# A change to a kernel

A Trainium2 kernel in raw Bass. Each change is traced through the code before it is run; then its result is given, and at the end why.

## The inputs

From the reference program:

~~~python
kernel_name = 'mk_flamingo_gated_d4_seqx_r8_0c566b'
~~~

The reference program's inputs, by name, type and shape:

~~~text
x: float32 [4, 512, 128]
ctx_1024: float32 [4, 32, 128]
mask_1x1xSxS2_ik0: int32 [1, 1, 512, 32]
g_xattn: float32 [4]
g_ffn: float32 [4]
L0_xattn_Wq: float32 [128, 128]
L0_xattn_bq: float32 [128]
L0_xattn_Aq: float32 [8, 128]
L0_xattn_Bq: float32 [128, 8]
L0_xattn_Wk: float32 [128, 128]
L0_xattn_bk: float32 [128]
L0_xattn_Ak: float32 [8, 128]
L0_xattn_Bk: float32 [128, 8]
L0_xattn_Wv: float32 [128, 128]
L0_xattn_bv: float32 [128]
L0_xattn_Av: float32 [8, 128]
L0_xattn_Bv: float32 [128, 8]
L0_xattn_Wo: float32 [128, 128]
L0_xattn_bo: float32 [128]
L0_xattn_Ao: float32 [8, 128]
L0_xattn_Bo: float32 [128, 8]
L0_ffn_gate_w: float32 [32, 128]
L0_ffn_gate_bias: float32 [32]
L0_ffn_expert_gate: float32 [32, 64, 128]
L0_ffn_expert_up: float32 [32, 64, 128]
L0_ffn_expert_down: float32 [32, 128, 64]
L0_ffn_shared_gate: float32 [128, 128]
L0_ffn_shared_up: float32 [128, 128]
L0_ffn_shared_down: float32 [128, 128]
L1_xattn_Wq: float32 [128, 128]
L1_xattn_bq: float32 [128]
L1_xattn_Wk: float32 [128, 128]
L1_xattn_bk: float32 [128]
L1_xattn_Wv: float32 [128, 128]
L1_xattn_bv: float32 [128]
L1_xattn_Wo: float32 [128, 128]
L1_xattn_bo: float32 [128]
L1_ffn_router_w: float32 [8, 128]
L1_ffn_w_fc: float32 [8, 128, 512]
L1_ffn_b_fc: float32 [8, 512]
L1_ffn_w_proj: float32 [8, 512, 128]
L1_ffn_b_proj: float32 [8, 128]
L2_xattn_weight: float32 [128, 128]
L2_xattn_kp_w: float32 [128, 128]
L2_xattn_kp_b: float32 [128]
L2_ffn_gate_w: bfloat16 [32, 128]
L2_ffn_bias: float32 [32]
L2_ffn_W1: bfloat16 [32, 128, 64]
L2_ffn_W3: bfloat16 [32, 128, 64]
L2_ffn_W2: bfloat16 [32, 64, 128]
L2_ffn_sw1: bfloat16 [64, 128]
L2_ffn_sw3: bfloat16 [64, 128]
L2_ffn_sw2: bfloat16 [128, 64]
L3_xattn_Wk: float32 [128, 128]
L3_xattn_Wv: float32 [128, 128]
L3_xattn_bv: float32 [128]
L3_xattn_Wq: float32 [128, 128]
L3_xattn_bq: float32 [128]
L3_xattn_Wo: float32 [128, 128]
L3_xattn_bo: float32 [128]
L3_ffn_router_w: float32 [128, 16]
L3_ffn_expert_bias: float32 [16]
L3_ffn_shared_w1: float32 [1, 128, 512]
L3_ffn_shared_w2: float32 [1, 128, 512]
L3_ffn_shared_w3: float32 [1, 512, 128]
L3_ffn_routed_w1: float32 [16, 128, 128]
L3_ffn_routed_w2: float32 [16, 128, 128]
L3_ffn_routed_w3: float32 [16, 128, 128]
~~~

## The kernel

This version passes the check below. Parts that the changes do not touch are left out, as marked.

~~~python
from contextlib import ExitStack
import concourse.bass as bass
import numpy as np
from concourse import mybir
F32 = mybir.dt.float32
F32R = mybir.dt.float32r
BF16 = mybir.dt.bfloat16
I32 = mybir.dt.int32
ALU = mybir.AluOpType
ACT = mybir.ActivationFunctionType
AX = mybir.AxisListType.X
B, S, D = 4, 512, 128
TB = S // 128
# ... lines 14 to 23 left out
NC = [r + s for r, s in zip(ROUTED, SHARED)]
CB = [B * sum(NC[:l]) for l in range(5)]
# ... lines 26 to 28 left out
FWD_RE_E, FWD_IM_E, FWD_RE_O, FWD_IM_O, W_IM_E, W_RE_E2, INV_RE_E, INV_IM_E, INV_RE_O, INV_IM_O = 0, 2, 4, 6, 8, 9, 10, 12, 14, 16
N_DFT = 18
C_ALL = C_DFT + N_DFT * 128
def constants():
# ... lines 33 to 42 left out
    for blk in range(2):
        n = (i + 128 * blk)[:, None]
        even, odd = 2 * np.pi * n * (2 * h) / 512, 2 * np.pi * n * (2 * h + 1) / 512
# ... lines 46 to 60 left out
    def link(self, ins):
        self.n += 1
        ins.then_inc(self.sem, 1)
        self.eng.wait_ge(self.sem, self.n)
def build(nc, a, out, stages=8):
    with ExitStack() as ctx:
        def sb(name, shape, dt=F32):
            return ctx.enter_context(nc.sbuf_tensor(name, shape, dt))
        def sem(name):
            return ctx.enter_context(nc.semaphore(name))
        psum = ctx.enter_context(nc.psum_tensor("psum", [128, 8, 512], F32))
        bank = [psum[:, i, :] for i in range(8)]
        G, U, W, ACC, T = bank[0:2], bank[2:4], bank[4:6], bank[6], bank[7]
# ... lines 74 to 76 left out
        dft = const[:, C_DFT:].rearrange("p (m h) -> p m h", m=N_DFT)
# ... lines 78 to 87 left out
        xn = sb("xn", [128, B * TB, D])
        xt = sb("xt", [128, 2, S])
# ... lines 90 to 96 left out
        hb = sb("hb", [128, 4, 512])
# ... lines 98 to 100 left out
        wk = sb("wk", [128, 6, 512])
        g_all = sb("g_all", [128, 8])
        tg = sb("tg", [128, 8])
# ... lines 104 to 114 left out
        kmod = sb("kmod", [128, B])
        ctx_mean = sb("ctx_mean", [128, B])
        w2conv = sb("w2conv", [128, 128])
# ... lines 118 to 127 left out
        tgn = sb("tgn", [128, 1])
# ... lines 129 to 166 left out
        v1 = xn[:, 2 * TB:, :].rearrange("p (a k) d -> p a (k d)", a=2)
        w3t = wk[:, 5, 0:384].rearrange("p (m d) -> p m d", m=3)
        ctxt = hb[:, 0, 0:128]
        kv3 = hb[:, 1, 0:256].rearrange("p (m c) -> p m c", m=2)
        ctx_nat = hb[:, 2, 0:128]
# ... lines 172 to 178 stand in the diff
        brow = xn[0:9, 13, :]
        small_bf = xn[:, 14:16, :].rearrange("p a b -> p (a b)").bitcast(BF16)
        sw_bf = small_bf[:, 0:384].rearrange("p (m d) -> p m d", m=3)
        gw2_bf = small_bf[0:32, 384:512]
        bproj = wk[0:24, 5, 384:512]
# ... lines 184 to 190 left out
        def cols4(t):
            return t[:, :].rearrange("p (k c) -> p k c", k=4)
# ... lines 193 to 236 left out
        def quad(r):
            if r < NQ0 - 1:
                return QL0[r][1], QL0[r][2], 0
            if r == NQ0 - 1:
# ... lines 241 to 249 stand in the diff
        def x_num(s, b):
            return UPDATES.index((s, b)) + 1
# ... lines 252 to 258 stand in the diff
            l = max(n for n in range(4) if CB[n] <= k)
            on_dve = min(max(k + 1 - CB[1], 0), B * NC[1]) // 4
            if low_on(l, (k - CB[l]) % NC[l]) == "dve":
# ... lines 262 to 270 left out
        NORM_AT, OUT_AT, XN_AT, ADD_AT, XHI_AT, XLO_AT, SCORE_AT = 0, 2, 3, 3, 5, 6, 8
        ROUTE_AT = [(8, 9, 10, 11, 12, 13, 13), (16, 16, 16, 17, 18, 19, 20), (8, 8, 8, 9, 10, 11, 12), (8, 8, 8, 9, 10, 11, 12)]
        COUNT_AT = 10
        WEIGH_AT = [14, 21, 14, 13]
# ... lines 275 to 286 stand in the diff
        def split_round(l, b, c):
            if l == 3 or c % 4 != 1 or c > 14:
# ... lines 289 to 293 left out
        def _(sp):
# ... lines 295 to 305 left out
            for r in range(NQ):
                if r == QBASE[2]:
                    sp.wait_ge(q["x_done"], x_num(2, 3))
                    sp.dma_start(dft, a["consts"][:, C_DFT:].rearrange("p (m h) -> p m h", m=N_DFT)).then_inc(d_dft, 16)
# ... lines 310 to 358 left out
        def _(pool):
# ... lines 360 to 372 left out
            def rsqrt(s, b):
                pool.wait_ge(q["veps_set"], norm_num(s, b))
                pool.tensor_tensor(rstd[:, :], veps[:, :], neghalf[:, :], ALU.pow).then_inc(q["rstd_set"], 1)
# ... lines 376 to 409 left out
            def router_exp(b, k):
                pool.wait_ge(q["rsm_sub"], b + 1)
# ... lines 412 to 414 left out
            def count2(b):
                pool.wait_ge(q["m_done"], b + 1)
                m_ = selm[:, :, 0:32]
                if b >= 1:
                    pool.tensor_copy(run[:, 0, :], run[:, TB, :]).then_inc(q["pool"], 1)
                for t in range(TB):
                    if b or t:
                        pool.wait_ge(q["pool"], 5 * b + t)
                    pool.tensor_tensor(run[:, t + 1, :], run[:, t, :], m_[:, t, :], ALU.add).then_inc(q["pool"], 1)
                pool.wait_ge(q["pool"], 5 * b + TB)
                pool.tensor_copy(run_bf[:, :, :], run[:, 0:TB, :]).then_inc(q["cum_need"], 1)
            def prob1(i):
                pool.wait_ge(q["s_rec"], i + 1)
                p = wk[:, i % 4, :].rearrange("p (h t) -> p h t", h=HEADS)
                pool.tensor_tensor(p, p, sm1[:, i % 2, :].unsqueeze(2).broadcast_to([128, HEADS, KEYS]),
                                   ALU.mult).then_inc(q["s_prob"], 1)
            for s in range(stages):
                l = s // 2
                if s == 2:
                    pool.wait_ge(q["x_done"], 8)
                    kbd(0)
                    vbd(0)
                    for i in range(16):
# ... lines 438 to 443 left out
                        if k == 2 and b + 1 < B:
                            vbd(b + 1)
# ... lines 446 to 463 stand in the diff
                    pool.tensor_copy(wa_hi[:, 48:51, :], sw_t[:, :, :]).then_inc(q["shared2"], 1)
                for b in range(B):
                    for c in range(NC[l]):
# ... lines 467 to 469 left out
                        if n is not None:
                            if c == NORM_AT:
                                rsqrt(6, n)
                            if c == ADD3_AT:
# ... lines 474 to 487 stand in the diff
        @block.scalar
        def _(act):
# ... lines 490 to 494 left out
            act.activation(tg[:, :], g_all[:, :], ACT.Tanh).then_inc(q["act"], 1)
            act.wait_ge(q["prep_sb"], 9)
            act.activation(rw_hi[:, :], rw[:, :], ACT.Copy).then_inc(q["prep_act"], 1)
            def weights0(r):
                act.wait_ge(q["l0w_ps"], r + 1)
                slot, n, _ = quad(r)
                act.activation(wa_hi[:, slot:slot + n, :], cols4(T)[:, 0:n, :], ACT.Copy).then_inc(q["l0w_hi"], 1)
            def xf(s, b):
                act.wait_ge(q["xt_ps"], tnum(s, b))
                act.activation(xt[:, 0 if s == 2 else b % 2, :], T[:, :], ACT.Copy).then_inc(q["T_free"], 1)
            def softmax_exp(l, b):
# ... lines 506 to 508 left out
                act.activation(wk[:, 2 + b % 2, 0:n], wk[:, b % 2, 0:n], ACT.Exp).then_inc(q["s_exp"], 1)
            def prob_t(l, b):
# ... lines 511 to 513 left out
                act.activation(wk[0:KEYS, 4 + b % 2, :], T[0:KEYS, :], ACT.Copy).then_inc(q["T_free"], 1)
            def exp1(i):
                act.wait_ge(q["s_sub"], i + 1)
                act.activation(wk[:, i % 4, :], wk[:, i % 4, :], ACT.Exp).then_inc(q["s_exp"], 1)
            def prob_t1(i):
# ... lines 519 to 521 left out
                act.activation(wk[:, 4 + i % 2, :], W[i % 2][:, :], ACT.Copy).then_inc(q["p_sb"], 1)
# ... lines 523 to 532 left out
            def pre_x(l, b):
                s = 2 * l + 1
                act.wait_ge(q["xt_ps"], tnum(s, b))
                act.activation(xt_hi[:, b % 2, :], T[:, :], ACT.Copy).then_inc(q["xhi_done"], 1)
            def pre_score(l, b):
                act.wait_ge(q["logits_ps"], fnum(l, b))
                E = N_EXP[l]
                src = T[:, 0:TB * E].rearrange("p (k e) -> p k e", k=TB)
                if l == 1:
                    act.wait_ge(q["rsm_sub"], b + 1)
                    act.activation(rt[:, :, 0:E], rt[:, :, 0:E], ACT.Exp).then_inc(q["score_done"], 1)
                    return
                act.activation(rt[:, :, 0:E], src, ACT.Tanh, scale=0.5).then_inc(q["score_done"], 1)
            def pre_comb(l, b):
                rows = 3 * N_EXP[l]
                act.wait_ge(q["combt_ps"], fnum(l, b))
                act.activation(comb_t[0:rows, b % 2, :], T[:, :].bitcast(BF16)[0:rows, 0:S], ACT.Copy).then_inc(q["combt_done"], 1)
# ... lines 550 to 577 left out
            def project_out(b, j):
# ... lines 579 to 585 left out
                ins.then_inc(q["T_free"], 1)
# ... lines 587 to 597 left out
            for s in range(stages):
                l = s // 2
                if s == 0:
# ... lines 601 to 604 left out
                    for i in range(16):
# ... lines 606 to 614 left out
                                project_out(i // 4 + 1, i % 4 - 1)
                        if stages > 1:
                            if i == 13:
# ... lines 618 to 624 stand in the diff
                    value1(0)
                    exp1(0)
                    for i in range(16):
# ... lines 628 to 637 left out
                                value1(b + 1)
                        if stages > 3:
                            if i == 12:
# ... lines 641 to 653 stand in the diff
                            if c == OUT_AT and b >= 1:
                                out_t(l, b - 1)
                            k = b * NC[l] + c
# ... lines 657 to 673 left out
                            elif b + 1 < B:
                                if c == XHI_AT:
                                    pre_x(l, b + 1)
                                if c == SCORE_AT and l != 1:
                                    pre_score(l, b + 1)
                                if c == COMBT_AT[l]:
# ... lines 680 to 686 stand in the diff
                                i = spectrum_at(c, 4)
                                if i is not None:
                                    act.wait_ge(q["w_ps"], i + 1)
                                    act.activation(wk[:, i, :], T[:, :], ACT.Copy).then_inc(q["w_sb"], 1)
                                    act.wait_ge(q["w_sb"], i + 1)
                                    act.sem_inc(q["T_free"], 1)
# ... lines 693 to 698 left out
        def _(pe):
            t_uses = [0]
            def use_t():
                if t_uses[0]:
                    pe.wait_ge(q["T_free"], t_uses[0])
                t_uses[0] += 1
            def mm(o, l, r, start, stop):
                return pe.matmul(o, l, r, start=start, stop=stop, skip_group_check=True)
# ... lines 707 to 764 left out
            def xt_in(s, b):
                pe.wait_ge(q["ln_done"], norm_num(s, b))
                use_t()
                for k in range(TB):
                    last = pe.transpose(T[:, 128 * k:128 * k + 128], xn[:, xn_rows(s, b) + k, :], ident)
                last.then_inc(q["xt_ps"], 1)
# ... lines 771 to 778 left out
            def probs_t(b):
                pe.wait_ge(q["s_prob"], softmax_num(3, b) + 1)
                use_t()
                for k in range(TB):
                    last = pe.transpose(T[0:KEYS, 128 * k:128 * k + 128], wk[:, 2 + b % 2, KEYS * k:KEYS * k + KEYS], ident)
                last.then_inc(q["p_ps"], 1)
            def values(b):
                use_t()
# ... lines 787 to 792 stand in the diff
                q1_base[b] = t_uses[0]
            def value1(b):
                pe.wait_ge(q["vbd_done"], b + 1)
                use_t()
# ... lines 797 to 801 left out
            def scores1(i):
                b, k = divmod(i, TB)
                if k == 0:
                    pe.wait_ge(q["T_free"], q1_base[b])
# ... lines 806 to 819 left out
            def values1(i):
                b, k = divmod(i, TB)
                pe.wait_ge(q["p_sb"], i + 1)
                if k == 0:
                    pe.wait_ge(q["T_free"], v1_base[b])
                if k == 0 and b >= 1:
                    pe.wait_ge(q["x_done"], x_num(2, b - 1))
# ... lines 827 to 831 left out
            def logits(l, b):
                pe.wait_ge(q["xlo_done"], fnum(l, b))
                use_t()
                E, off = N_EXP[l], (0, 32, 40, 72)[l]
                for k in range(TB):
                    o = T[:, E * k:E * k + E]
                    hi, lo = (t[:, b % 2, 128 * k:128 * k + 128] for t in (xt_hi, xt_lo))
                    rh, rl = rw_hi[:, off:off + E], rw_lo[:, off:off + E]
                    mm(o, lo, rl, True, False)
                    mm(o, lo, rh, False, False)
                    mm(o, hi, rl, False, False)
                    last = mm(o, hi, rh, False, True)
                last.then_inc(q["logits_ps"], 1)
            def running(b):
                pe.wait_ge(q["cum_need"], b + 1)
                use_t()
                o = T[:, 0:128].rearrange("p (k e) -> p k e", k=TB)
                mm(o, tri_bf[:, :], sel_bf[:, :, :], True, False)
                mm(o, ones_bf[:, :], run_bf[:, :, :], False, True).then_inc(q["cum_ps"], 1)
            def comb_in(l, b):
                rows = 3 * N_EXP[l]
                pe.wait_ge(q["comb_done"], fnum(l, b))
                use_t()
                for k in range(TB):
                    last = pe.transpose(T[:, :].bitcast(BF16)[0:rows, 128 * k:128 * k + 128], chl[:, k, 0:rows], ident_bf[:, :])
                last.then_inc(q["combt_ps"], 1)
            def gu(l, b, c):
# ... lines 859 to 861 left out
                hi, lo = xt_hi[:, b % 2, :], xt_lo[:, b % 2, :]
# ... lines 863 to 867 left out
                if l == 1:
                    if k - CB[1] >= 4:
                        pe.wait_ge(q["sg_done"], k - 3)
                    product(bank[k % 4][:, :], gs).then_inc(q["g_done"], 1)
                    if c % 4 == 0:
                        e = k // 4
                        if k - CB[1] >= 8:
                            pe.wait_ge(q["h_done"], k - 4)
                        if c == 0:
                            pe.wait_ge(q["combt_done"], fnum(l, b))
# ... lines 878 to 888 stand in the diff
                if c < ROUTED[l]:
                    if N_EXP[l] == 32:
                        pick = pair_sel[:, 2 * c:2 * c + 2, :].rearrange("p e i -> p (e i)")
                    else:
                        pick = sel16[:, c:c + 1].broadcast_to([48, 128])
                    last = mm(W[k % 2][:, :], pick, comb_t[0:3 * N_EXP[l], b % 2, :], True, True)
                last.then_inc(q["u_done"], 1)
            def down(l, b, c):
                k = knum(l, b, c)
# ... lines 898 to 904 stand in the diff
                    if l == 1:
                        for j in range(3):
# ... lines 907 to 931 left out
            def scores0(i):
                b, k = divmod(i, TB)
                pe.wait_ge(q["T_free"], ready0[(b, 1)])
# ... lines 935 to 948 left out
            def values0(i):
# ... lines 950 to 952 left out
                pe.wait_ge(q["T_free"], ready0[(b, 2)])
# ... lines 954 to 959 left out
            for s in range(stages):
                l = s // 2
                if s == 0:
# ... lines 963 to 966 left out
                    for i in range(16):
# ... lines 968 to 979 left out
                        if stages > 1:
                            if i == 13:
                                xt_in(1, 0)
# ... lines 983 to 989 stand in the diff
                    value1(0)
                    scores1(0)
                    scores1(1)
                    for i in range(16):
# ... lines 994 to 1006 left out
                        if stages > 3:
                            if i == 12:
                                xt_in(3, 0)
# ... lines 1010 to 1026 stand in the diff
                            xt_in(s, b)
                        elif part == 1:
                            logits(l, b)
                        elif part == 2 and l == 2:
# ... lines 1031 to 1038 stand in the diff
                    for c in range(AHEAD):
                        gu(l, 0, c)
                    for b in range(B):
                        for c in range(NC[l]):
# ... lines 1043 to 1049 left out
                            if n is not None:
# ... lines 1051 to 1062 left out
                                if c == 15 and l == 3:
                                    comb_in(3, n)
                            elif b + 1 < B:
                                for at, p in ((PE_XN, 0), (PE_LOGITS, 1), (PE_RUN, 2), (PE_COMB[l], 3)):
                                    if c == at:
# ... lines 1068 to 1074 stand in the diff
                                    for j in range(B):
                                        last = pe.transpose(T[:, 128 * j:128 * j + 128], xt[:, 0, 128 * j:128 * j + 128], ident)
                                    last.then_inc(q["dwt_ps"], 1)
                                i = spectrum_at(c, 0)
                                if i is not None:
# ... lines 1080 to 1082 left out
                                    mm(T[:, :], dft[:, m, :], wk[:, 5, :], True, True).then_inc(q["w_ps"], 1)
                    out_back(l, B - 1)
        @block.vector
        def _(dve):
# ... lines 1087 to 1089 left out
            def norm(s, b):
                moments(s, b)
                scale_rows(s, b)
            def moments(s, b):
                if norm_num(s, b) > 1:
                    dve.wait_ge(q["ln_done"], norm_num(s, b) - 1)
                if s == 0:
                    dve.wait_ge(d_x[b], 16)
                else:
                    dve.wait_ge(q["x_done"], x_num(s - 1, b))
                for k in range(TB):
                    last = dve.bn_stats(stats[:, k, :], x[:, TB * b + k, :])
                link(last)
                for k in range(TB):
                    last = dve.bn_aggr(mv[:, k, :], stats[:, k, :])
                link(last)
                dve.tensor_scalar(veps[:, :], mv[:, :, 1], EPS, None, ALU.add).then_inc(q["veps_set"], 1)
            def scale_rows(s, b):
                dve.wait_ge(q["rstd_set"], norm_num(s, b))
                before = [n for n in NORMS[:NORMS.index((s, b))] if xn_rows(*n) == xn_rows(s, b)][-1:]
                if before and before[0][0] != 4:
                    dve.wait_ge(q["xt_ps"], tnum(*before[0]))
                for k in range(TB):
                    last = dve.tensor_scalar(xn[:, xn_rows(s, b) + k, :], x[:, TB * b + k, :], mv[:, k, 0:1], rstd[:, k:k + 1],
                                             ALU.subtract, ALU.mult)
                last.then_inc(q["ln_done"], 1)
# ... lines 1116 to 1126 left out
                dve.sem_inc(q["T_free"], 1)
# ... lines 1128 to 1145 left out
            def sums1(i):
# ... lines 1147 to 1151 left out
                dve.tensor_scalar(sm1[:, i % 2, :], sm[:, :], anykeep[:, i % TB:i % TB + 1], None, ALU.mult).then_inc(q["s_rec"], 1)
                dve.wait_ge(q["s_rec"], i + 1)
            def update(s, b, src, scale):
                dve.scalar_tensor_tensor(x[:, TB * b:TB * b + TB, :], cols4(src), scale, x[:, TB * b:TB * b + TB, :],
                                         ALU.mult, ALU.add).then_inc(q["x_done"], 1)
            def lo_x(l, b):
                dve.wait_ge(q["xhi_done"], fnum(l, b))
                dve.tensor_tensor(xt_lo[:, b % 2, :], T[:, :], xt_hi[:, b % 2, :].bitcast(F32), ALU.subtract).then_inc(q["xlo_done"], 1)
                dve.wait_ge(q["xlo_done"], fnum(l, b))
                dve.sem_inc(q["T_free"], 1)
# ... lines 1162 to 1178 left out
            def route_shift(l, b):
                if l == 1:
                    E = N_EXP[l]
                    s_ = rt[:, :, 0:E]
                    dve.wait_ge(q["logits_ps"], fnum(l, b))
                    src = T[:, 0:TB * E].rearrange("p (k e) -> p k e", k=TB)
                    link(dve.tensor_reduce(wsum[:, :], src, AX, ALU.max))
                    dve.tensor_tensor(s_, src, wsum[:, :].unsqueeze(2).broadcast_to([128, TB, E]), ALU.subtract).then_inc(q["rsm_sub"], 1)
            def route(l, b):
                for part in (route_scores, route_pairs, route_groups, route_top, route_mark, route_chosen, route_weigh):
                    part(l, b)
            def route_scores(l, b):
                E = N_EXP[l]
                s_ = rt[:, :, 0:E]
                c_ = ch[:, :, 0:E]
                if fnum(l, b) > 1:
                    dve.wait_ge(q["comb_done"], fnum(l, b) - 1)
                if l == 1:
                    dve.wait_ge(q["score_done"], fnum(l, b))
                    dve.sem_inc(q["T_free"], 1)
                    link(dve.tensor_reduce(wsum[:, :], s_, AX, ALU.add))
                    link(dve.reciprocal(wrec[:, :], wsum[:, :]))
                    link(dve.tensor_tensor(c_, s_, wrec[:, :].unsqueeze(2).broadcast_to([128, TB, E]), ALU.mult))
                    s_ = c_
                else:
                    dve.wait_ge(q["score_done"], fnum(l, b))
                    dve.sem_inc(q["T_free"], 1)
                    off = {0: 0, 2: 32, 3: 64}[l]
                    link(dve.tensor_scalar(s_, s_, 0.5, 0.5, ALU.mult, ALU.add))
                    link(dve.tensor_tensor(c_, s_, rb[:, off:off + E].unsqueeze(1).broadcast_to([128, TB, E]), ALU.add))
# ... lines 1209 to 1237 left out
            def route_top(l, b):
                top_values(ch, N_EXP[l], TOP_K[l])
            def route_mark(l, b):
                top_mark(ch, N_EXP[l], TOP_K[l], mr)
            def route_chosen(l, b):
                E = N_EXP[l]
                s_ = (ch if l == 1 else rt)[:, :, 0:E]
                m_ = selm[:, :, 0:E]
                last = dve.tensor_scalar(m_, mr[:, :, 0:E], TAKEN / 2, None, ALU.is_gt)
                link(last)
                if l == 2:
                    dve.tensor_copy(sel_bf[:, :, :], m_).then_inc(q["m_done"], 1)
                w_ = wsel[:, :, 0:E]
                link(dve.tensor_tensor(w_, m_, s_, ALU.mult))
            def route_weigh(l, b):
                E = N_EXP[l]
                w_ = wsel[:, :, 0:E]
                if l != 3:
                    link(dve.tensor_reduce(wsum[:, :], w_, AX, ALU.add))
                    if l == 0:
                        link(dve.tensor_scalar(wsum[:, :], wsum[:, :], 1e-20, None, ALU.add))
                    if l == 2:
                        link(dve.tensor_scalar(wsum[:, :], wsum[:, :], 1e-12, None, ALU.max))
                    link(dve.reciprocal(wrec[:, :], wsum[:, :]))
                    if l == 0:
                        link(dve.tensor_scalar(wrec[:, :], wrec[:, :], 2.5, None, ALU.mult))
                    link(dve.tensor_tensor(w_, w_, wrec[:, :].unsqueeze(2).broadcast_to([128, TB, E]), ALU.mult))
            def route_end(l, b):
                E = N_EXP[l]
                m_, w_ = selm[:, :, 0:E], wsel[:, :, 0:E]
                if l == 2:
# ... lines 1269 to 1271 left out
                    dve.sem_inc(q["T_free"], 1)
# ... lines 1273 to 1280 left out
            def combt_free(l, b):
                dve.wait_ge(q["combt_done"], fnum(l, b))
                dve.sem_inc(q["T_free"], 1)
            def mult(l, b, c):
                k = knum(l, b, c)
                h = hb[:, k % 4, :]
                dve.wait_ge(q["sg_done"], k + 1)
                if l == 1:
                    dve.wait_ge(q["u_done"], UB[1] + (k - CB[1]) // 4 + 1)
                    dve.tensor_tensor(h, h, W[(k // 4) % 2][:, :], ALU.mult).then_inc(q["h_done"], 1)
                    return
                dve.wait_ge(q["u_done"], UB[l] + k - CB[l] + 1)
                if c < ROUTED[l]:
                    link(dve.tensor_tensor(h, h, U[k % 2][:, :], ALU.mult))
                    dve.tensor_tensor(h, h, W[k % 2][:, :], ALU.mult).then_inc(q["h_done"], 1)
                else:
                    dve.tensor_tensor(h, h, U[k % 2][:, :], ALU.mult).then_inc(q["h_done"], 1)
            def low(l, b, c):
                k = knum(l, b, c)
# ... lines 1300 to 1305 stand in the diff
                dve.tensor_tensor(wa_lo[:, slot:slot + n, :], cols4(T)[:, 0:n, :], wa_hi[:, slot:slot + n, :].bitcast(F32),
                                  ALU.subtract).then_inc(q["l0w_lo"], 1)
                dve.wait_ge(q["l0w_lo"], r + 1)
                dve.sem_inc(q["T_free"], 1)
                dve.sem_inc(q["stage_used"], 1)
# ... lines 1311 to 1319 left out
            def update0(i):
# ... lines 1321 to 1325 left out
                dve.scalar_tensor_tensor(x[:, i, :], ACC[:, 0:128], sm[:, 0:1], x[:, i, :],
                                         ALU.mult, ALU.add).then_inc(q["z_up"], 1)
                if i % TB == TB - 1:
                    dve.wait_ge(q["z_up"], i + 1)
                    dve.sem_inc(q["x_done"], 1)
# ... lines 1331 to 1335 left out
            dve.tensor_copy(lora_bt[:, :, :], cols4(bank[3])[0:R]).then_inc(ps, 1)
            norm(0, 0)
            dve.wait_ge(q["prep_ps"], 3)
            dve.scalar_tensor_tensor(w0, cols4(bank[6]), 2.0, w0t, ALU.mult, ALU.add).then_inc(ps, 1)
            norm(0, 1)
            dve.wait_ge(q["prep_ps"], 5)
            dve.tensor_copy(w1t, cols4(bank[1])).then_inc(ps, 1)
# ... lines 1343 to 1387 left out
            for s in range(stages):
                l = s // 2
                if s == 0:
# ... lines 1391 to 1411 left out
                    if stages > 1:
                        route_pairs(0, 0)
                        route_groups(0, 0)
                        route_top(0, 0)
                        route_mark(0, 0)
# ... lines 1417 to 1423 stand in the diff
                    for i in range(16):
                        b, k = divmod(i, TB)
# ... lines 1426 to 1437 left out
                        if stages > 3:
# ... lines 1439 to 1444 left out
                            if i == 15:
                                route_scores(1, 0)
                                route_top(1, 0)
                                route_mark(1, 0)
                                route_chosen(1, 0)
                                route_weigh(1, 0)
# ... lines 1451 to 1497 stand in the diff
                            if (b or c) and low_on(l, (c - 1) % NC[l]) == "dve":
                                low(l, *divmod(b * NC[l] + c - 1, NC[l]))
                            if c == ADD_AT and b >= 1:
                                dve.wait_ge(q["outt_ps"], fnum(l, b - 1))
                                update(s, b - 1, T, tg[:, 4 + l:5 + l])
                                dve.wait_ge(q["x_done"], x_num(s, b - 1))
                                dve.sem_inc(q["T_free"], 1)
                            n = next3(l, b)
                            if n is not None:
# ... lines 1507 to 1514 left out
                                if c == ADD3_AT:
                                    dve.wait_ge(q["pv_ps"], softmax_num(3, n) + 1)
                                    update(6, n, T, tg[:, 3:4])
                                    dve.wait_ge(q["x_done"], x_num(6, n))
                                    dve.sem_inc(q["T_free"], 1)
# ... lines 1520 to 1536 left out
                            elif b + 1 < B:
# ... lines 1538 to 1545 left out
                                for part, at in zip((route_scores, route_pairs, route_groups, route_top, route_mark, route_chosen, route_weigh), ROUTE_AT[l]):
                                    if c == at:
                                        part(l, b + 1)
                                if c == WEIGH_AT[l]:
# ... lines 1550 to 1566 stand in the diff
                    update(s, B - 1, T, tg[:, 4 + l:5 + l])
                    dve.wait_ge(q["x_done"], x_num(s, B - 1))
                    dve.sem_inc(q["T_free"], 1)
# ... lines 1570 to 1595 left out
~~~

## The check

Each version is built for the chip and then run in the instruction-level simulator with its race detector on. The run must end, and the outputs must be finite and agree with the reference within bounds. A version can fail by a data race, a semaphore race, a deadlock, NaN or inf, wrong values, a read of memory that it has not written, or a refusal by the build. The simulator fills memory that was never written with NaN and refuses most reads of bytes that still belong to an earlier tile.

## Change 1, to the kernel above

~~~diff
--- before.py
+++ after.py
@@ -172,7 +172,8 @@
         kpw_nat = hb[:, 3, 0:128]
         sw_nat = hb[:, 2, 128:512].rearrange("p (m d) -> p m d", m=3)
         rw = hb[:, 3, 128:216]
-        xn4 = xn[:, :, :].rearrange("p (m k) d -> p m (k d)", m=4)
+        freq, halves = xn[:, 2 * TB:3 * TB, :], xn[:, 3 * TB:4 * TB, :]
+        prod2 = wk[:, 5, :].rearrange("p (m d) -> p m d", m=4)
         lora_a, lora_bt = [wk[0:R, i, :].rearrange("p (m d) -> p m d", m=4) for i in (3, 4)]
         lora_b = xn[:, 8, 0:4 * R].rearrange("p (m r) -> p m r", m=4)
         rw_nat, bfc_nat = xn[0:32, 9:12, :], xn[0:32, 12, :]
@@ -241,9 +242,10 @@
                 return 48, 3, 0
             layer = 1 if r < QBASE[2] else 2 if r < QBASE[3] else 3
             return QN[layer][r - QBASE[layer]][1:] + (layer,)
-        NORMS = [(s, b) for s in range(6) for b in range(B)] + [(s, b) for b in range(B) for s in (6, 7)]
-        UPDATES = [(s, b) for s in range(5) for b in range(B)] + [(5, 0), (5, 1), (5, 2), (6, 0), (5, 3),
-                   (6, 1), (7, 0), (6, 2), (7, 1), (6, 3), (7, 2), (7, 3)]
+        NORMS = [(s, b) for s in range(3) for b in range(B)] + [(3, 0), (3, 1), (3, 2), (4, 0), (3, 3), (4, 1), (4, 2),
+                 (5, 0), (5, 1), (4, 3), (5, 2), (5, 3)] + [(s, b) for b in range(B) for s in (6, 7)]
+        UPDATES = [(s, b) for s in range(3) for b in range(B)] + [(3, 0), (4, 0), (3, 1), (4, 1), (3, 2), (4, 2), (3, 3),
+                   (4, 3), (5, 0), (5, 1), (5, 2), (6, 0), (5, 3), (6, 1), (7, 0), (6, 2), (7, 1), (6, 3), (7, 2), (7, 3)]
         X_ORDER = [n for n in NORMS if n[0] != 4]
         def norm_num(s, b):
             return NORMS.index((s, b)) + 1
@@ -252,7 +254,7 @@
         def tnum(s, b):
             return X_ORDER.index((s, b)) + 1
         def xn_rows(s, b):
-            return TB * (b if s == 4 else b % 2)
+            return TB * (2 if s == 4 else b % 2)
         def low_on(l, c):
             return "dve" if l == 1 and c % 4 == 3 else "pool"
         def wait_low(eng, k):
@@ -275,12 +277,19 @@
         COMBT_AT = [16, 23, 16, 15]
         PE_BACK, PE_XN, PE_LOGITS, PE_RUN = 0, 2, 5, 11
         PE_COMB = [13, 19, 13, 12]
-        NORM2_AT, XN2_AT, NORM3_AT, XN3_AT = 4, 7, 9, 12
+        NORM2_AT, XN2_AT = 4, 7
         AHEAD = 3
-        TAP_AT, PE_TAP, TAPW_AT, PE_SPEC = 6, 5, 9, 8
+        TAP_AT, PE_TAP, TAPW_AT, PE_SPEC = 7, 7, 11, 8
         ADD3_AT = 9
         def next3(l, b):
             return b + 1 if l == 3 and b + 1 < B else 0 if l == 2 and b + 1 == B else None
+        def fft_steps(l, b):
+            if l == 1 and b >= 1:
+                return b - 1, (9, 11, 9, 13, 12, 16)
+            if l == 2 and b == 0:
+                return 3, (6, 8, 7, 11, 9, 13)
+            return None, (None,) * 6
+        PRE5 = (17, 19, 17, 20, 21, 19, 22, 23, 24, 25, 28, 27, 30)
         def spectrum_at(c, lag):
             i, odd = divmod(c - lag - PE_SPEC, 2)
             return i if 0 <= i < 5 and not odd else None
@@ -446,18 +455,14 @@
                         if i == 11:
                             rsqrt(s + 1, 0)
                     continue
-                if s == 6:
+                if s in (4, 6):
                     continue
                 if s % 2 == 0:
-                    for b in range(3 if s == 4 else 2, B):
+                    for b in range(2, B):
                         rsqrt(s, b)
                     if s == 0:
                         rsqrt(1, 0)
                     continue
-                if l == 2:
-                    rsqrt(s, 0)
-                if l == 2:
-                    count2(0)
                 if s == 3:
                     pool.wait_ge(q["x_done"], 8)
                     pool.wait_ge(q["prep_sb"], 10)
@@ -474,14 +479,23 @@
                                 rsqrt(7, n)
                         elif b + 1 < B and c == NORM_AT:
                             rsqrt(s, b + 1)
+                        n, at = fft_steps(l, b)
+                        if n is not None and c == at[0]:
+                            rsqrt(4, n)
+                        if l == 1 and b + 1 == B:
+                            if c == PRE5[0]:
+                                rsqrt(5, 0)
+                            if c == PRE5[8]:
+                                count2(0)
                         if l == 1 and b + 1 < B and c in range(SCORE_AT, SCORE_AT + 8, 2):
                             router_exp(b + 1, (c - SCORE_AT) // 2)
                         if l == 2 and b + 1 < B and c == COUNT_AT:
                             count2(b + 1)
-                        if b + 1 == B and l < 2:
-                            for j, at in enumerate((NORM_AT, NORM2_AT, NORM3_AT)):
-                                if c == at and (j < 2 or s == 3):
-                                    rsqrt(s + 1, j)
+                        if l == 0 and b + 1 == B:
+                            if c == NORM_AT:
+                                rsqrt(2, 0)
+                            if c == NORM2_AT:
+                                rsqrt(2, 1)
                         r = split_round(l, b, c)
                         if r is not None:
                             split_low(r)
@@ -618,7 +632,7 @@
                                 pre_x(0, 0)
                             if i == 15:
                                 pre_score(0, 0)
-                elif s == 6:
+                elif s in (4, 6):
                     continue
                 elif s == 2:
                     query1(0)
@@ -641,13 +655,9 @@
                                 pre_x(1, 0)
                             if i == 15:
                                 pre_score(1, 0)
-                elif s == 4:
-                    pass
                 else:
-                    if l == 2:
-                        pre_x(l, 0)
-                        pre_score(l, 0)
-                    pre_comb(l, 0)
+                    if l != 2:
+                        pre_comb(l, 0)
                     for b in range(B):
                         for c in range(NC[l]):
                             unit(l, b, c)
@@ -680,7 +690,14 @@
                                     pre_comb(l, b + 1)
                             elif s == 1 and c == XHI_AT:
                                 xf(s + 1, 0)
-                            elif s == 3:
+                            if l == 1 and b + 1 == B:
+                                if c == PRE5[3]:
+                                    pre_x(2, 0)
+                                if c == PRE5[6]:
+                                    pre_score(2, 0)
+                                if c == PRE5[12]:
+                                    pre_comb(2, 0)
+                            if l == 1 and b == 0:
                                 if c == TAPW_AT:
                                     act.wait_ge(q["dwt_ps"], 1)
                                     act.activation(wk[:, 5, :], T[:, :], ACT.Copy).then_inc(q["T_free"], 1)
@@ -787,6 +804,23 @@
                 for k in range(TB):
                     last = mm(T[:, 128 * k:128 * k + 128], wk[0:KEYS, 4 + b % 2, 128 * k:128 * k + 128], v3[:, b, :], True, True)
                 last.then_inc(q["pv_ps"], 1)
+            def transform(n):
+                pe.wait_ge(q["fft_in"], n + 1)
+                use_t()
+                for i, (m, j) in enumerate(((FWD_RE_E, 0), (FWD_IM_E, 0), (FWD_RE_O, 2), (FWD_IM_O, 2))):
+                    o = T[:, 128 * i:128 * i + 128]
+                    mm(o, dft[:, m, :], halves[:, j, :], True, False)
+                    last = mm(o, dft[:, m + 1, :], halves[:, j + 1, :], False, True)
+                last.then_inc(q["fft_ps"], 1)
+            def inverse(n):
+                pe.wait_ge(q["prod_done"], n + 1)
+                use_t()
+                for i, (re, im, j) in enumerate(((INV_RE_E, INV_IM_E, 0), (INV_RE_E + 1, INV_IM_E + 1, 0),
+                                                 (INV_RE_O, INV_IM_O, 2), (INV_RE_O + 1, INV_IM_O + 1, 2))):
+                    o = T[:, 128 * i:128 * i + 128]
+                    mm(o, dft[:, re, :], freq[:, j, :], True, False)
+                    last = mm(o, dft[:, im, :], freq[:, j + 1, :], False, True)
+                last.then_inc(q["inv_ps"], 1)
             def query1(b):
                 use_t()
                 mm(T[:, :], wq1[:, :], xt[:, 0, :], True, True).then_inc(q["q1_ps"], 1)
@@ -878,11 +912,11 @@
                         mm(W[e % 2][:, :], sel8[:, c // 4:c // 4 + 1].broadcast_to([24, 128]),
                            comb_t[0:24, b % 2, :], True, True).then_inc(q["u_done"], 1)
                     return
-                if k - CB[l] >= 2 or l == 3:
-                    pe.wait_ge(q["sg_done"], k - 1)
+                if k - CB[l] >= 2 or l >= 2:
+                    pe.wait_ge(q["sg_done"], max(k - 1, CB[2]) if l == 2 else k - 1)
                 product(G[k % 2][:, :], gs).then_inc(q["g_done"], 1)
-                if k - CB[l] >= 2 or l == 3:
-                    pe.wait_ge(q["h_done"], k - 1)
+                if k - CB[l] >= 2 or l >= 2:
+                    pe.wait_ge(q["h_done"], max(k - 1, CB[2]) if l == 2 else k - 1)
                 last = product(U[k % 2][:, :], us)
                 if c == 0:
                     pe.wait_ge(q["combt_done"], fnum(l, b))
@@ -898,7 +932,7 @@
                 s = slots(l, c)[2]
                 wh, wl = (wa_hi, wa_lo) if l in (0, 2) else (wb_hi, wb_lo)
                 if c == 0:
-                    if b or l == 3:
+                    if b or l >= 2:
                         pe.wait_ge(q["outt_done"], fnum(l, b) - 1)
                     else:
                         pe.wait_ge(q["x_done"], x_num(2 * l, B - 1))
@@ -983,7 +1017,7 @@
                             if i == 14:
                                 logits(0, 0)
                     values0(15)
-                elif s == 6:
+                elif s in (4, 6):
                     continue
                 elif s == 2:
                     query1(0)
@@ -1010,17 +1044,6 @@
                             if i == 13:
                                 logits(1, 0)
                     values1(15)
-                elif s == 4:
-                    pe.wait_ge(q["fft_in"], 1)
-                    for i, (m, lo) in enumerate(((FWD_RE_E, 0), (FWD_IM_E, 0), (FWD_RE_O, 2), (FWD_IM_O, 2))):
-                        mm(bank[i][:, :], dft[:, m, :], hb[:, lo, :], True, False)
-                        mm(bank[i][:, :], dft[:, m + 1, :], hb[:, lo + 1, :], False, True).then_inc(q["fft_ps"], 1)
-                    yo = [xn4[:, 0, :], xn4[:, 2, :], hb[:, 0, :], hb[:, 2, :]]
-                    for i, (bk, mr_, mi_, re, im) in enumerate(((4, INV_RE_E, INV_IM_E, yo[0], yo[1]), (5, INV_RE_E + 1, INV_IM_E + 1, yo[0], yo[1]),
-                                                               (6, INV_RE_O, INV_IM_O, yo[2], yo[3]), (7, INV_RE_O + 1, INV_IM_O + 1, yo[2], yo[3]))):
-                        pe.wait_ge(q["prod_done"], 1 + i // 2)
-                        mm(bank[bk][:, :], dft[:, mr_, :], re, True, False)
-                        mm(bank[bk][:, :], dft[:, mi_, :], im, False, True).then_inc(q["inv_ps"], 1)
                 else:
                     def pre(b, part):
                         if part == 0:
@@ -1031,8 +1054,8 @@
                             running(b)
                         elif part == 3:
                             comb_in(l, b)
-                    for p in range(0 if l == 2 else 3, 4):
-                        pre(0, p)
+                    if l != 2:
+                        pre(0, 3)
                     pe.wait_ge(q["stage_used"], NQ if l == 3 else QBASE[l + 1])
                     if l == 2:
                         pe.wait_ge(q["shared2"], 1)
@@ -1068,7 +1091,21 @@
                                         pre(b + 1, p)
                             elif s == 1 and c == PE_XN:
                                 xt_in(s + 1, 0)
-                            elif s == 3:
+                            n, at = fft_steps(l, b)
+                            if c == at[2]:
+                                transform(n)
+                            if c == at[4]:
+                                inverse(n)
+                            if l == 1 and b + 1 == B:
+                                if c == PRE5[2]:
+                                    xt_in(5, 0)
+                                if c == PRE5[5]:
+                                    logits(2, 0)
+                                if c == PRE5[9]:
+                                    running(0)
+                                if c == PRE5[11]:
+                                    comb_in(2, 0)
+                            if l == 1 and b == 0:
                                 if c == PE_TAP:
                                     pe.wait_ge(q["dw_done"], 1)
                                     use_t()
@@ -1300,6 +1337,37 @@
                 dve.wait_ge(q["hhi_done"], k + 1)
                 dve.tensor_tensor(h_lo[:, k % 3, :], hb[:, k % 4, :], h_hi[:, k % 3, :].bitcast(F32),
                                   ALU.subtract).then_inc(q["hlo_dve"], 1)
+            def split_halves(n):
+                dve.wait_ge(q["ln_done"], norm_num(4, n))
+                dve.tensor_tensor(halves[:, 0:2, :], freq[:, 0:2, :], freq[:, 2:4, :], ALU.add)
+                dve.tensor_tensor(halves[:, 2:4, :], freq[:, 0:2, :], freq[:, 2:4, :], ALU.subtract).then_inc(q["fft_in"], 1)
+            def filter_products(n):
+                dve.wait_ge(q["w_sb"], 5)
+                dve.wait_ge(q["fft_ps"], n + 1)
+                dve.wait_ge(q["fft_in"], n + 1)
+                w = wk[:, 0:5, 128 * n:128 * n + 128]
+                xr_e, xi_e, xr_o, xi_o = [T[:, 128 * i:128 * i + 128].unsqueeze(1).broadcast_to([128, 2, 128]) for i in range(4)]
+                dve.tensor_tensor(freq[:, 0:2, :], w[:, 0:2, :], xr_e, ALU.mult)
+                dve.tensor_tensor(prod2[:, 0:2, :], w[:, 1:3, :], xi_e, ALU.mult)
+                dve.tensor_tensor(freq[:, 2:4, :], w[:, 3:5, :], xr_o, ALU.mult)
+                dve.tensor_tensor(prod2[:, 2, :], w[:, 4, :], T[:, 384:512], ALU.mult)
+                link(dve.tensor_tensor(prod2[:, 3, :], w[:, 3, :], T[:, 384:512], ALU.mult))
+                dve.sem_inc(q["T_free"], 1)
+                dve.tensor_tensor(freq[:, 0:4:2, :], freq[:, 0:4:2, :], prod2[:, 0:4:2, :], ALU.subtract)
+                dve.tensor_tensor(freq[:, 1:4:2, :], freq[:, 1:4:2, :], prod2[:, 1:4:2, :], ALU.add).then_inc(q["prod_done"], 1)
+            def fft_update(n):
+                if n == 0:
+                    link(dve.tensor_scalar(tgn[:, :], tg[:, 2:3], -1.0, None, ALU.mult))
+                xv = x[:, TB * n:TB * n + TB, :].rearrange("p (h k) d -> p h k d", h=2)
+                even, odd = cols4(T)[:, 0:2, :], cols4(T)[:, 2:4, :]
+                dve.wait_ge(q["inv_ps"], n + 1)
+                for h in range(2):
+                    last = dve.scalar_tensor_tensor(xv[:, h], even, tg[:, 2:3], xv[:, h], ALU.mult, ALU.add)
+                link(last)
+                dve.scalar_tensor_tensor(xv[:, 0], odd, tg[:, 2:3], xv[:, 0], ALU.mult, ALU.add)
+                dve.scalar_tensor_tensor(xv[:, 1], odd, tgn[:, 0:1], xv[:, 1], ALU.mult, ALU.add).then_inc(q["x_done"], 1)
+                dve.wait_ge(q["x_done"], x_num(4, n))
+                dve.sem_inc(q["T_free"], 1)
             def weights0(r):
                 slot, n, _ = quad(r)
                 dve.wait_ge(q["l0w_hi"], r + 1)
@@ -1417,7 +1485,7 @@
                         route_chosen(0, 0)
                         route_weigh(0, 0)
                         route_end(0, 0)
-                elif s == 6:
+                elif s in (4, 6):
                     continue
                 elif s == 2:
                     shift1(0)
@@ -1451,47 +1519,9 @@
                                 route_end(1, 0)
                     dve.wait_ge(q["pv_ps"], 16)
                     update(s, 3, ACC, tg[:, 1:2])
-                elif s == 4:
-                    norm(s, 3)
-                    dve.wait_ge(q["ln_done"], norm_num(s, B - 1))
-                    blk = xn[:, :, :].rearrange("p (b k) d -> p b k d", b=B)
-                    hv = hb[:, :, :].rearrange("p m (b d) -> p m b d", b=B)
-                    dve.tensor_tensor(hv[:, 0], blk[:, :, 0, :], blk[:, :, 2, :], ALU.add)
-                    dve.tensor_tensor(hv[:, 1], blk[:, :, 1, :], blk[:, :, 3, :], ALU.add)
-                    dve.tensor_tensor(hv[:, 2], blk[:, :, 0, :], blk[:, :, 2, :], ALU.subtract)
-                    dve.tensor_tensor(hv[:, 3], blk[:, :, 1, :], blk[:, :, 3, :], ALU.subtract).then_inc(q["fft_in"], 1)
-                    dve.wait_ge(q["w_sb"], 5)
-                    dve.wait_ge(q["fft_in"], 1)
-                    for par in range(2):
-                        y = xn4 if par == 0 else hb
-                        xr, xi = bank[2 * par], bank[2 * par + 1]
-                        wr, wi, wr2 = (wk[:, 0, :], wk[:, 1, :], wk[:, 2, :]) if par == 0 else (wk[:, 3, :], wk[:, 4, :], wk[:, 3, :])
-                        dve.wait_ge(q["fft_ps"], 4 if par == 1 else 2)
-                        dve.tensor_tensor(y[:, 0, :], wr, xr[:, :], ALU.mult)
-                        dve.tensor_tensor(y[:, 1, :], wi, xi[:, :], ALU.mult)
-                        dve.tensor_tensor(y[:, 2, :], wi, xr[:, :], ALU.mult)
-                        link(dve.tensor_tensor(y[:, 3, :], wr2, xi[:, :], ALU.mult))
-                        dve.tensor_tensor(y[:, 0, :], y[:, 0, :], y[:, 1, :], ALU.subtract)
-                        dve.tensor_tensor(y[:, 2, :], y[:, 2, :], y[:, 3, :], ALU.add).then_inc(q["prod_done"], 1)
-                    link(dve.tensor_scalar(tgn[:, :], tg[:, 2:3], -1.0, None, ALU.mult))
-                    xv = x[:, :, :].rearrange("p (b h k) d -> p b h k d", b=B, h=2)
-                    even, odd = [psum[:, m:m + 2, :].rearrange("p k (b d) -> p b k d", b=B) for m in (4, 6)]
-                    dve.wait_ge(q["inv_ps"], 2)
-                    for b in range(B):
-                        for h in range(2):
-                            last = dve.scalar_tensor_tensor(xv[:, b, h], even[:, b], tg[:, 2:3], xv[:, b, h], ALU.mult, ALU.add)
-                    link(last)
-                    dve.wait_ge(q["inv_ps"], 4)
-                    for b in range(B):
-                        dve.scalar_tensor_tensor(xv[:, b, 0], odd[:, b], tg[:, 2:3], xv[:, b, 0], ALU.mult, ALU.add)
-                        dve.scalar_tensor_tensor(xv[:, b, 1], odd[:, b], tgn[:, 0:1], xv[:, b, 1], ALU.mult, ALU.add).then_inc(q["x_done"], 1)
                 else:
-                    if l == 2:
-                        norm(s, 0)
-                        lo_x(l, 0)
-                        route(l, 0)
-                        route_end(l, 0)
-                    combt_free(l, 0)
+                    if l != 2:
+                        combt_free(l, 0)
                     for b in range(B):
                         for c in range(NC[l]):
                             mult(l, b, c)
@@ -1550,17 +1580,48 @@
                                     route_end(l, b + 1)
                                 if c == COMBT_AT[l]:
                                     combt_free(l, b + 1)
-                            elif l < 2:
-                                if s == 3 and c == TAP_AT:
-                                    for j in range(B):
-                                        last = dve.tensor_scalar(xt[:, 0, 128 * j:128 * j + 128], w2conv[:, :], kmod[:, j:j + 1], None, ALU.mult)
-                                    last.then_inc(q["dw_done"], 1)
-                                for j, (at, xn_at) in enumerate(((NORM_AT, XN_AT), (NORM2_AT, XN2_AT), (NORM3_AT, XN3_AT))):
-                                    if j < 2 or s == 3:
-                                        if c == at:
-                                            moments(s + 1, j)
-                                        if c == xn_at:
-                                            scale_rows(s + 1, j)
+                            n, at = fft_steps(l, b)
+                            if c == at[0]:
+                                moments(4, n)
+                            if c == at[1]:
+                                scale_rows(4, n)
+                                split_halves(n)
+                            if c == at[3]:
+                                filter_products(n)
+                            if c == at[5]:
+                                fft_update(n)
+                            if l == 0 and b + 1 == B:
+                                if c == NORM_AT:
+                                    moments(2, 0)
+                                if c == XN_AT:
+                                    scale_rows(2, 0)
+                                if c == NORM2_AT:
+                                    moments(2, 1)
+                                if c == XN2_AT:
+                                    scale_rows(2, 1)
+                            if l == 1 and b == 0 and c == TAP_AT:
+                                for j in range(B):
+                                    last = dve.tensor_scalar(xt[:, 0, 128 * j:128 * j + 128], w2conv[:, :], kmod[:, j:j + 1], None, ALU.mult)
+                                last.then_inc(q["dw_done"], 1)
+                            if l == 1 and b + 1 == B:
+                                if c == PRE5[0]:
+                                    moments(5, 0)
+                                if c == PRE5[1]:
+                                    scale_rows(5, 0)
+                                if c == PRE5[4]:
+                                    lo_x(2, 0)
+                                if c == PRE5[6]:
+                                    route_scores(2, 0)
+                                if c == PRE5[7]:
+                                    route_top(2, 0)
+                                    route_mark(2, 0)
+                                if c == PRE5[8]:
+                                    route_chosen(2, 0)
+                                    route_weigh(2, 0)
+                                if c == PRE5[10]:
+                                    route_end(2, 0)
+                                if c == PRE5[12]:
+                                    combt_free(2, 0)
                     if low_on(l, NC[l] - 1) == "dve":
                         low(l, B - 1, NC[l] - 1)
                     dve.wait_ge(q["outt_ps"], fnum(l, B - 1))
~~~

### Trace

1. Hunks in order.
 - 172: `xn4` goes. `freq` = `xn` rows 8-11, `halves` = rows 12-15, `prod2` = `wk[:, 5]`.
 - 241, 252: `NORMS` and `UPDATES` are interleaved; stage 4 norms write rows 8-11.
 - 275: `TAP_AT, PE_TAP, TAPW_AT` become 7, 7, 11; `fft_steps` and `PRE5` are new.
 - Pool: drops stage 4 and the l == 2 prologue, adds `rsqrt(4, n)`, `rsqrt(5, 0)`, `count2(0)`.
 - Scalar: the layer 2 prologue moves into layer 1's last batch; the tap work moves from b == 3 to b == 0.
 - PE: `transform` and `inverse` each take T through `use_t`; the stage 4 block with banks 0-7 goes; `sg_done`, `h_done` and `outt_done` waits are widened for l == 2; taps move to b == 0.
 - Vector: `split_halves`, `filter_products` and `fft_update` are new; the stage 4 block goes; the layer 2 routing moves into b == 3 of layer 1.

2. `freq` and `halves`. `scale_rows(4, n)` writes rows 8-11 and its `ln_done` is awaited before `split_halves`. The two tensor_tensors write rows 12-13 and 14-15. `fft_in` sits on the second; DVE is in order, and the reader waits `fft_in` >= n + 1. Could `filter_products` overwrite `freq` while it is still being read? Only DVE reads it before that, and the wait on `fft_in` covers both reads. For the next n, `scale_rows` needs the PE's read of `freq` in `inverse(n)` to be over; `before[0][0] != 4` skips a wait, but `fft_update(n)` has waited `inv_ps` >= n + 1 earlier on the same engine. Closed.

3. `prod2` is `wk[:, 5]`, which the spectrum matmuls read. `filter_products` waits `w_sb` >= 5, and each `w_sb` follows the matmul that read slot 5. Closed. `tensor_tensor` of an SBUF tensor with T has one PSUM input, which is legal for VectorE.

4. The order of update numbers. `UPDATES` has (3,0),(4,0),(3,1),(4,1),(3,2),(4,2),(3,3),(4,3). In layer 1 b = 1, update (3,0) runs at DVE `ADD_AT` = 3 and fft_update(0) at 16; (3,1) follows in b = 2. (3,3) comes after the loop and (4,3) in layer 2 b = 0 at 13. The numbers match program order. `NORMS` for b = 1: (3,2) at c = 0, (4,0) at 9; for b = 2: (3,3), (4,1); b = 3: (4,2) at 9, (5,0) at 17; l == 2 b == 0: (5,1) at 0, then (4,3) at 6. This matches.

5. T is one bank with one counter. `use_t` waits `T_free` >= the number of all earlier uses, so PE cannot take T until every earlier user has been released. Steps on PE run about `AHEAD` = 3 units behind the products they have issued: the prologue issues gu for c = 0, 1, 2. The passing code's spacing agrees: `xt_in` at PE 2 needs the release after `ADD_AT` = 3, and `logits` at PE 5 needs `lo_x` at DVE 6.

6. Taps in layer 1, b = 0. Previously they ran in the branch `elif s == 3`, that is when b + 1 == B and no `pre(b + 1, p)` was issued. Now b = 0 has both. PE in b = 0: c = 2 `xt_in(3, 1)`; c = 5 `logits(1, 1)` calls `use_t`; c = 7 (`PE_TAP`) `pe.wait_ge(q["dw_done"], 1)` then `use_t()`. `dw_done` comes from DVE at `TAP_AT` = 7, reachable.

7. Question: who releases the T that `logits(1, 1)` took? `route_shift` reads T and increments `rsm_sub`, not `T_free`. `router_exp` on Pool takes the `rsm_sub` result at c = 8, 10, 12, 14. The release is in `route_scores`: for l == 1, `dve.wait_ge(q["score_done"], fnum(l, b))` then `dve.sem_inc(q["T_free"], 1)`. Its place is `ROUTE_AT[1][0]` = 16. Before the change the next T use after PE 5 was `PE_COMB[1]` = 19, which the release at 16 precedes. Now the next use is at PE c = 7.

8. Can DVE reach c = 16 while PE is held at c = 7? Each DVE trip begins with `mult(l, b, c)`, which waits `sg_done` >= k + 1. That comes from the scalar unit after `g_done` of the same k, which PE's `gu` posts. With a lead of three, PE held at c = 7 has issued gu up to about c = 10. `mult(1, 0, 11)` then waits for `sg_done` of unit 11, which needs a product that PE issues only after the held `use_t`. DVE stops at 11, five trips short of 16. Pool is also far from `score_done`, since its last `router_exp` part is at 14 and its trips follow h units. Scalar stops at the same unit.

9. Could an unseen line release T earlier? Lines 412 to 414 of `router_exp` are left out. The printed `sem_inc` in `route_scores` is the release that pairs with the one `use_t` of `logits`; a second one would put the count one ahead and let every later use overtake its reader. The printed accounting leaves no slack: the count at the tap is one short. The cycle is PE c = 7 -> `T_free` -> DVE c = 16 -> `sg_done` -> `g_done` -> PE.

10. The same shape recurs at b = 1 and 2: `logits(1, b + 1)` at PE 5, `transform` at PE 9, release at DVE 16. At b = 3 there are no logits for a next batch, and `transform` 9, release 13, `inverse` 12, release 16, `xt_in` 17 fit the lead. `PRE5`: `xt_in` at 17, `lo_x` at 21, `logits` at 19 fit as well. So the steps fit among themselves, but not with the layer 1 router that holds T from 5 to 16.

11. Weighing: buffer reuse and update order close in steps 2 to 4. The T cycle in step 7 does not depend on timing, since PE executes in order and waits on a count that only a later DVE trip can supply. It occurs in layer 1's first batch, before any FFT work. The forecast is a hang in which PE waits on `T_free` at the tap.

Verdict before the run: it deadlocks (chance of passing: 8 in 100).

### Result

The version deadlocked.

~~~text
DeadlockException: Deadlock detected!
simulate(): machine quiescent with 37 timeline(s) still parked — deadlock:
  core 0 I-10634: parked on SemWait { wait: SyncWait { sync_type: semaphore, id: 134, ant_name: Some("sg_done"), wait_mode: sem_ge_imm, wait_value: Some(80), wait_reg: None }, receive_overhead_ns: 11 }
  core 0 I-142: parked on SemWait { wait: SyncWait { sync_type: semaphore, id: 157, ant_name: Some("stage_used"), wait_mode: sem_ge_imm, wait_value: Some(33), wait_reg: None }, receive_overhead_ns: 0 }
  core 0 I-1952: parked on SemWait { wait: SyncWait { sync_type: semaphore, id: 132, ant_name: Some("g_done"), wait_mode: sem_ge_imm, wait_value: Some(80), wait_reg: None }, receive_overhead_ns: 4 }
  core 0 I-484: parked on SemWait { wait: SyncWait { sync_type: semaphore, id: 136, ant_name: Some("hhi_done"), wait_mode: sem_ge_imm, wait_value: Some(79), wait_reg: None }, receive_overhead_ns: 35 }
[cut]
~~~

## Trying a fix

Steps 7 to 10 found it. `sg_done` 80 is `mult(1, 0, 11)` and `g_done` 80 the activation feeding it, likely with `CB[1]` = 68. The message is cut before T. `route_shift` must release T after its subtraction, for the taps and for `transform` alike, replacing the release in `route_scores`.

~~~diff
--- before.py
+++ after.py
@@ -1222,4 +1222,6 @@
                     link(dve.tensor_reduce(wsum[:, :], src, AX, ALU.max))
                     dve.tensor_tensor(s_, src, wsum[:, :].unsqueeze(2).broadcast_to([128, TB, E]), ALU.subtract).then_inc(q["rsm_sub"], 1)
+                    dve.wait_ge(q["rsm_sub"], b + 1)
+                    dve.sem_inc(q["T_free"], 1)
             def route(l, b):
                 for part in (route_scores, route_pairs, route_groups, route_top, route_mark, route_chosen, route_weigh):
@@ -1233,5 +1235,4 @@
                 if l == 1:
                     dve.wait_ge(q["score_done"], fnum(l, b))
-                    dve.sem_inc(q["T_free"], 1)
                     link(dve.tensor_reduce(wsum[:, :], s_, AX, ALU.add))
                     link(dve.reciprocal(wrec[:, :], wsum[:, :]))
~~~

After the subtraction nobody reads these logits in T: the exponentials and `route_scores` work on `rt`. The wait on `rsm_sub` covers both reads, and the release is moved, so the count stays right. The call of `route_shift` is left out; it likely stands near unit 8, within the lead of PE at 7 and 9. The remaining risk is the moved tap and spectrum work, whose tightest step is T at PE 8 against scalar 11, and a buffer race that the hang hid. Chance of passing: 77 in 100.

The patched version passed the check.

The run confirms that moving the release cures the cycle and that the taps, `transform` and `inverse` then fit around the router; the patched version was not run on a chip. It shows no buffer race behind the hang. No order is added beyond the release's own wait on `rsm_sub`, and nothing of the change is given up. The place of the `route_shift` call and the value of `CB[1]` remain guesses at left-out lines.

## Why change 1 failed

The deciding rule is in the code: one `T_free` count serves every user of T, and each engine executes in order, so a release must stand on a trip that its engine can reach while PE is held. Before the change the taps ran at `b + 1 == B`, where no next batch's logits are issued, and no `transform` ran in these loops. The same waits would hang a chip.

The trace in hindsight. The forecast was right. Steps 7 and 8 decided it, and both hold. Step 9 took it that the left-out `router_exp` lines hold no release; the passing run, with one release moved and the total unchanged, supports that. Step 10 expects the same clash at b = 1 and 2. The failing run did not get that far, so this was not seen; the patched version, which releases T early for every batch, passes there too.

To carry over. When a new user of a buffer that one count guards is moved into a loop trip, list every taker and releaser of that buffer in that trip. Check that each release comes on a trip that the releasing engine can reach while the producer is held at the next take.
